# A change to a kernel

A Trainium2 kernel in Tile. Each change is traced through the code before it is run; then its result is given, and at the end why.

## The kernel

This version passes the check below. Parts that the changes do not touch are left out, as marked.

~~~python
from contextlib import ExitStack
import concourse.bass as bass
import concourse.tile as tile
from concourse import bass_isa, mybir
from concourse.masks import make_identity
from concourse._compat import with_exitstack
FP = mybir.dt.float32
FR = mybir.dt.float32r
AF = mybir.ActivationFunctionType
ALU = mybir.AluOpType
AX = mybir.AxisListType
PSUM = bass.MemoryType.PSUM
DRAM = bass.MemoryType.DRAM
P = 128
D = 512
NC = 4
T = 64
# ... lines 18 to 20 left out
G = 4
# ... lines 22 to 24 left out
SPLITS = [[0, 1, 2], [3, 4, 5]]
DIN = 1024
NCH = 8
NST = 16
HO = 1360
H8 = 170
NDN = 11
ISC = 128.0 ** -0.5
LAST_STAGE = 6
# ... lines 34 to 40 stand in the diff
        out += [2 * k, 2 * k + 1]
        if k == 5:
            out.append(12)
    return out
def rows_of(t):
    return TAIL if t == 12 else P
class Kernel:
    def __init__(self, ctx, tc, ins, out):
        self.ctx, self.tc, self.nc = ctx, tc, tc.nc
        self.i = ins
        self.out = out
        self.B = ins["x"].shape[0] // T
        self.n = 0
    def nm(self, s):
        self.n += 1
        return f"{s}_{self.n}"
    def sb(self, tag, shape, dt=FP, bufs=None, pool=None):
        if pool is None:
            pool, bufs = self.cp, bufs or self.bufs.get(tag)
        return pool.tile(shape, dt, name=self.nm(tag), tag=tag, bufs=bufs)
    def split(self, hi, lo, src, bias=None, eng=None):
        nc = self.nc
        eng = eng or nc.vector
        if bias is None:
            nc.scalar.copy(hi, src)
            eng.tensor_tensor(lo, src, hi.bitcast(FP), ALU.subtract)
# ... lines 67 to 84 stand in the diff
        nc.scalar.activation(out, out, AF.Exp, scale=-1.0)
        nc.vector.tensor_tensor(w, w, out, ALU.mult)
        nc.vector.scalar_tensor_tensor(out, w, 2.0, out, ALU.subtract, ALU.mult, reverse0=True)
    def layernorm(self, out, x, n, pool):
        nc = self.nc
        st = self.sb("ln_st", [P, 6], pool=pool)
        mv = self.sb("ln_mv", [P, 2], pool=pool)
# ... lines 92 to 98 stand in the diff
        c = self.ctx.enter_context(self.tc.tile_pool(name="const", bufs=1))
# ... lines 100 to 105 stand in the diff
            return t
        self.bq = ld("bq", [P, 32])
        self.bk = ld("bk", [P, NKV])
        self.bv = ld("bv", [P, NKV])
    def consts2(self):
        nc, i = self.nc, self.i
        c = self.c
        def ld(name, shape):
            t = c.tile(shape, FP, name="c_" + name)
            nc.sync.dma_start(out=t, in_=i[name])
            return t
        self.cw = ld("conv_w", [P, NCH, 4])
        self.cb = ld("conv_b", [P, NCH])
        self.bdt = ld("b_dt", [P, NCH])
        alog = ld("A_log", [P, NCH, NST])
        self.Dp = ld("Dp", [P, NCH])
        self.sgn_in = ld("sgn_in", [P, NC, 8])
        self.sgn_dn = ld("sgn_dn", [P, NDN, 8])
# ... lines 124 to 127 left out
        self.rmean = ld("rmean", [64, 1])
        self.A = c.tile([P, NCH, NST], FP, name="c_A")
        nc.scalar.activation(self.A, alog, AF.Exp)
        nc.vector.tensor_scalar(self.A, self.A, -1.0, None, ALU.mult)
    def scratch(self):
        d = self.ctx.enter_context(self.tc.tile_pool(name="scr", bufs=1, space=DRAM))
        self.d = d
        def t(name, shape):
            return d.tile(shape, FP, name="d_" + name)
# ... lines 137 to 140 left out
        self.wout_s = [t(f"wout{h}", [P, 2, D]) for h in range(NCH)]
        self.wat_s = [[t(f"wat{m}_{c}", [P, 2, D]) for c in range(NC)] for m in range(4)]
        self.ffn_s = [t(f"ffn{c}", [P, D]) for c in range(NC)]
        self.gu_s = [[t(f"gu{m}_{c}", [P, HO]) for c in range(NC)] for m in range(2)]
        self.dn_s = [t(f"dn{c}", [P, D]) for c in range(NDN)]
        self.bc_s = [t(f"bc{g}", [32, P]) for g in range(B // 2)]
    def q_ln(self, p):
# ... lines 148 to 150 left out
        self.qT = p.tile([P, 2, NC, NQ], FR, name="q_lnT", bufs=1)
        for g in range((NQ + P - 1) // P):
# ... lines 153 to 157 left out
            tp = self.acc()
# ... lines 159 to 162 left out
    def q_split(self, src, w):
# ... lines 164 to 166 left out
        h = self.sb("q_wh", [P, 2, NC, w], FR, pool=p, bufs=2)
        self.split(h[:, 0], h[:, 1], t)
        return h
    def q_head(self, kv):
        nc, i, p = self.nc, self.i, self.qp
        NQ = self.B * T
        nc.sync.dma_start(out=self.wk_s[kv], in_=self.q_split(i["Wk"][kv], P).bitcast(FP))
        for gh in range(2):
            wh = self.q_split(i["Wq"][kv, :, :, gh * 256 : (gh + 1) * 256], 256)
            qt = [self.sb("q_t", [P, self.B, 2, T], FR, pool=p, bufs=3) for _ in range(2)]
            for g in range(2):
                ps = self.acc()
                k = 0
                for c in range(NC):
                    for a, b in ((0, 0), (0, 1), (1, 0)):
                        nc.tensor.matmul(
                            ps[:, :NQ], lhsT=wh[:, a, c, g * P : (g + 1) * P], rhs=self.qT[:, b, c, :], start=k == 0, stop=k == 11
# ... lines 184 to 187 left out
                self.split(qt[0][:, :, g, :], qt[1][:, :, g, :], psv, bias=self.bq[:, h : h + 1])
                yield 2.6
            for hl in range(2):
                nc.sync.dma_start(
                    out=self.q_s[kv][:, :, hl, 2 * gh : 2 * gh + 2].rearrange("b p g t -> p b (g t)"),
                    in_=qt[hl].rearrange("p b g t -> p b (g t)").bitcast(FP),
                )
        if kv % 2 == 0:
            nc.sync.dma_start(out=self.wv_s[kv // 2], in_=self.q_split(i["Wv"][kv // 2], 256).bitcast(FP))
    def x_ctx(self, b, k):
        nc = self.nc
        o, w = BLK[k]
        if k == 5:
            t = self.sb("cxt", [P, 2, NC, 322], FR, pool=self.xp, bufs=1)
        else:
            t = self.sb("cxb", [P, 2, NC, 256], FR, pool=self.xp, bufs=5)
# ... lines 204 to 208 left out
    def x_v(self, b, j, ts):
        nc = self.nc
        if j not in self.wv_t:
            w = self.sb("wv", [P, 2, NC, 256], FR, pool=self.xp, bufs=1)
            nc.sync.dma_start(out=w.bitcast(FP), in_=self.wv_s[j])
            self.wv_t = {j: w}
        w = self.wv_t[j]
        for tp in ts:
            ps = self.px.tile([P, 2, 256], FP, name=self.nm("v_ps"), tag="kv", bufs=KVB)
# ... lines 218 to 232 left out
    def x_ks(self, b, i, s):
        nc = self.nc
        if s == 0:
            w = self.sb("wk", [P, 2, NC, P], FR, pool=self.xp, bufs=2)
            nc.sync.dma_start(out=w.bitcast(FP), in_=self.wk_s[i])
            q = self.sb("q", [P, 2, 256], FR, pool=self.xp, bufs=2)
            nc.sync.dma_start(out=q.bitcast(FP), in_=self.q_s[i][b].rearrange("p l g t -> p l (g t)"))
            self.wq[(b, i)] = (w, q)
        w, q = self.wq[(b, i)]
        ts = tiles_of(s)
        S = self.sb("S", [P, 7, 256], pool=self.xp, bufs=3)
        def kblock(blk):
            wd = BLK[blk][1]
            cx = self.ctxb[(b, blk)]
            ps = self.px.tile([P, D], FP, name=self.nm("k_ps"), tag="kv", bufs=KVB)
# ... lines 248 to 252 left out
            kt = self.sb("kt", [P, 2, 322], FR, pool=self.xp, bufs=2)
            self.split(kt[:, 0, :wd], kt[:, 1, :wd], ps[:, :wd], bias=self.bk[:, i : i + 1])
            return kt
        def sblock(blk, kt, n):
            for g in [(0, 1)] + ([(2,)] if blk == 5 else []):
                sp = self.px.tile([P, 2, 256], FP, name=self.nm("s_ps"), tag="kv", bufs=KVB)
                r = P
                for gi, u in enumerate(g):
                    r = rows_of(2 * blk + u)
                    for k, (a, m) in enumerate(((0, 0), (0, 1), (1, 0))):
                        nc.tensor.matmul(sp[:r, gi, :], lhsT=kt[:, a, u * P : u * P + r], rhs=q[:, m, :], start=k == 0, stop=k == 2)
# ... lines 264 to 273 left out
        nf = len([t for t in ts if t != 12])
        mx = self.sb("mx", [P, 256], pool=self.xp, bufs=1)
        nc.vector.tensor_reduce(mx, S[:, :nf, :].rearrange("p n q -> p q n"), AX.X, ALU.max)
        if nf < len(ts):
# ... lines 278 to 283 left out
        if s > 0:
            e = self.M[(b, i, s - 1)]
            nc.vector.tensor_tensor(e, e, M, ALU.subtract)
            nc.scalar.activation(e, e, AF.Exp, scale=ISC)
            self.e[(b, i, s)] = e
        for n0 in range(0, len(ts), 2):
            n1 = min(n0 + 2, len(ts))
            r = rows_of(ts[n1 - 1])
            m = n1 - n0
            sv = S[:r, n0:n1, :]
            nc.vector.tensor_tensor(sv, sv, M[:r, None, :].to_broadcast([r, m, 256]), ALU.subtract)
            nc.scalar.activation(sv, sv, AF.Exp, scale=ISC)
# ... lines 296 to 298 left out
        if nf < len(ts):
# ... lines 300 to 306 left out
    def x_av(self, b, i, s):
        nc = self.nc
        ts = tiles_of(s)
        po = self.px.tile([P, 256], FP, name=self.nm("o_ps"), tag="o", bufs=OB)
        j, hc = i // 2, (i % 2) * P
        S = self.pt[(b, i, s)]
        for n, t in enumerate(ts):
            r = rows_of(t)
            nc.tensor.matmul(po, lhsT=self.v[(b, j, t)][:r, hc : hc + P], rhs=S[:r, n], start=n == 0, stop=n == len(ts) - 1)
        yield 0.43 * len(ts)
        if s == 0:
            oa = self.sb("oA", [P, 256], pool=self.xp, bufs=2)
            nc.scalar.copy(oa, po)
            self.oa[(b, i)] = oa
        else:
# ... lines 322 to 328 left out
            ot = self.sb("ot", [P, 256], pool=self.xp, bufs=3)
            nc.scalar.activation(ot, oa, AF.Identity, bias=self.bv[:, i : i + 1])
            self.ot[(b, i)] = ot
            yield 0.01
    def x_wo(self, b, j):
        nc = self.nc
        q0, n = self.place[b]
        if j == 0 and q0 == 0:
            x = self.xw.tile([P, D], FP, name=self.nm("x1"), tag="x1")
            self.x1[b] = x
            nc.sync.dma_start(out=x[:n], in_=self.i["x"][b * T : b * T + n, :])
            bo = self.sb("wo", [P, D], pool=self.xp, bufs=WOB)
# ... lines 341 to 343 left out
        ps = self.acc()
        for h in range(2 * G):
            w = self.sb("wo", [P, D], pool=self.xp, bufs=WOB)
            nc.sync.dma_start(out=w, in_=self.i["Wo"][2 * j * G + h])
            ot = self.ot[(b, 2 * j + h // G)]
            r0 = (h % 2) * T
            nc.tensor.matmul(ps[r0 : r0 + T], lhsT=ot[:, (h % G) * T : (h % G + 1) * T], rhs=w, start=h < 2, stop=h >= 2 * G - 2)
            if h % 2:
                yield 0.85
        t = self.sb("wo", [P, D], pool=self.xp, bufs=WOB)[q0 : q0 + T]
# ... lines 354 to 358 left out
    def x_all(self, batches):
        self.wv_t, self.v, self.wq, self.M, self.e, self.ss, self.pt, self.oa, self.ctxb, self.ot, self.x1 = {}, {}, {}, {}, {}, {}, {}, {}, {}, {}, {}
# ... lines 361 to 374 left out
        def v(pr, ts):
            need(pr[0], 1 if ts[0][0] >= 6 else 0)
            for c in self.x_v(pr[0], pr[1], ts):
                yield c, None
        def q(kv):
            if kv < NKV:
                for _ in self.q_head(kv):
                    yield 0, None
        yield from q(0)
        yield from ks(units[0])
        yield from q(1)
        yield from v(pairs[0], [(0, 1), (2, 3), (4, 5)])
        wo = None
        for n, u in enumerate(units):
            if n + 1 < len(units):
                yield from ks(units[n + 1])
# ... lines 391 to 398 left out
            pr, ts = vwork[n]
            if pr is not None:
                yield from v(pr, ts)
            if n < 16 and n % 2 == 1:
                yield from q(n // 2 + 2)
            if u[1] % 2 == 1 and u[2] == 1:
                wo = (u[0], u[1] // 2)
        for c in self.x_wo(*wo):
            yield c, None
        yield 0, wo[0]
    def prep(self):
        nc, i = self.nc, self.i
        self.consts2()
        def hilo(src, dst):
            w = self.sb("a2", [P, D])
            nc.sync.dma_start(out=w, in_=src)
            t = self.sb("b4", [P, 2, D], FR)
            self.split(t[:, 0], t[:, 1], w, eng=nc.gpsimd)
            nc.sync.dma_start(out=dst, in_=t.bitcast(FP))
        for h in range(NCH):
            hilo(i["W_outT"][h], self.wout_s[h])
            yield 1.5
        acc = self.sb("pf_acc", [P, 2, NC])
        fw = []
        for c in range(NC):
            w = self.sb("a2", [P, D])
            nc.sync.dma_start(out=w, in_=i["ffnT"][c])
            pos = self.sb("a2", [P, D])
            nc.vector.tensor_scalar(pos, w, 0.5, None, ALU.is_gt)
            nt = self.sb("a2", [P, D])
            nc.vector.scalar_tensor_tensor(nt, w, -0.5, pos, ALU.is_lt, ALU.subtract)
            t = self.sb("b4", [P, 2, D], FR)
            nc.scalar.activation(t[:, 0], nt, AF.Copy, scale=-1.0)
            nc.sync.dma_start(out=self.ffn_s[c], in_=t[:, 0].bitcast(FP))
            m = self.sb("a2", [P, D])
            nc.vector.tensor_tensor(m, t[:, 0].bitcast(FP), w, ALU.mult)
            nc.vector.tensor_reduce(acc[:, 0, c : c + 1], m, AX.X, ALU.add)
            nc.vector.tensor_reduce(acc[:, 1, c : c + 1], nt, AX.X, ALU.add, apply_absolute_value=True)
            yield 3
        tot = self.sb("pf_tot", [P, 2])
        nc.vector.tensor_reduce(tot, acc, AX.X, ALU.add)
        al = self.sb("pf_all", [P, 2])
        nc.gpsimd.partition_all_reduce(al, tot, P, bass_isa.ReduceOp.add)
        self.s_ffn = self.c.tile([P, 1], FP, name="s_ffn")
        d = self.sb("pf_d", [P, 2])
        nc.vector.tensor_scalar(d[:, 0:1], al[:, 1:2], 1.0, None, ALU.max)
        nc.vector.reciprocal(d[:, 0:1], d[:, 0:1])
        nc.vector.tensor_tensor(d[:, 0:1], d[:, 0:1], al[:, 0:1], ALU.mult)
        nc.vector.tensor_scalar(d[:, 1:2], al[:, 1:2], 0.0, None, ALU.is_equal)
        nc.vector.tensor_tensor(self.s_ffn, d[:, 0:1], d[:, 1:2], ALU.add)
        yield 1
        for m in range(4):
            for c in range(NC):
                hilo(i["attnT"][m, c], self.wat_s[m][c])
                yield 1.5
        self.s_oct = []
        sums = self.sb("po_s", [P, 4])
        for m, name in enumerate(("w_gate", "w_up", "w_down")):
            for hf in range(2):
                w = self.sb("a2", [P, D])
                nc.sync.dma_start(out=w[:, :340], in_=i[name][:, hf * 340 : (hf + 1) * 340])
                r = self.sb("po_r", [P, 2])
                nc.vector.tensor_reduce(r[:, hf : hf + 1], w[:, :340], AX.X, ALU.add, apply_absolute_value=True)
                if hf == 0:
                    nc.vector.tensor_copy(sums[:, m : m + 1], r[:, 0:1])
                else:
                    nc.vector.tensor_tensor(sums[:, m : m + 1], sums[:, m : m + 1], r[:, 1:2], ALU.add)
        self.oct = self.c.tile([P, 3], FP, name="s_oct")
        self.othr = self.c.tile([P, 2, 3], FP, name="s_othr")
        nc.gpsimd.partition_all_reduce(self.oct, sums[:, :3], P, bass_isa.ReduceOp.add)
        nc.vector.tensor_scalar(self.oct, self.oct, 1.0 / (8 * H8 * 64), None, ALU.mult)
        nc.vector.tensor_scalar(self.othr[:, 0], self.oct, 0.5, None, ALU.mult)
        nc.vector.tensor_scalar(self.othr[:, 1], self.oct, -0.5, None, ALU.mult)
        yield 1
        def tern(m, src, sgn, dst, w, ko):
            wt = self.sb("a2", [P, D])
            nc.sync.dma_start(out=wt[:, :w], in_=src)
            pos = self.sb("a2", [P, D])
            nc.vector.tensor_scalar(pos[:, :w], wt[:, :w], self.othr[:, 0, m : m + 1], None, ALU.is_gt)
            nc.vector.scalar_tensor_tensor(pos[:, :w], wt[:, :w], self.othr[:, 1, m : m + 1], pos[:, :w], ALU.is_lt, ALU.subtract)
            t = self.sb("b2", [P, D], FR)
            o = ko[1]
            nk = w // o
            nc.gpsimd.tensor_tensor(
                t[:, :w].rearrange("p (k o) -> p k o", o=o),
                pos[:, :w].rearrange("p (k o) -> p k o", o=o),
                sgn[:, :, None].to_broadcast([P, nk, o]),
                ALU.mult,
            )
            nc.sync.dma_start(out=dst, in_=t[:, :w].bitcast(FP))
        for m, name in enumerate(("gateM", "upM")):
            for c in range(NC):
                for k in range(0, 8, 2):
                    cs = slice(k * H8, (k + 2) * H8)
                    tern(m, i[name][c, :, cs], self.sgn_in[:, c, k : k + 2], self.gu_s[m][c][:, cs], 2 * H8, (2, H8))
                    yield 1.5
        for c in range(NDN):
            tern(2, i["downM"][c], self.sgn_dn[:, c, :], self.dn_s[c], D, (8, 64))
            yield 2
    def lnT(self, x, n, hl=True, tg="b2"):
        ln = self.sb(tg, [P, D])
        self.layernorm(ln, x, P, self.cp)
        return self.trT(ln, n, hl, tg)
    def trT(self, ln, n, hl=True, tg="b2"):
        nc = self.nc
        tp = self.acc().rearrange("p (c t) -> p c t", t=P)
        for c in range(NC):
            nc.tensor.transpose(tp[:, c, :], ln[:, c * P : (c + 1) * P], self.ident)
        if hl:
            r = self.sb("b4", [P, 2, NC, P], FR)
            self.split(r[:, 0], r[:, 1], tp)
            return lambda c, a: r[:, a, c, :]
        r = self.sb(tg, [P, NC, P], FP)
        nc.scalar.copy(r, tp)
        return lambda c, a: r[:, c, :]
    def acc(self):
        return self.pc.tile([P, D], FP, name=self.nm("acc"), tag="acc", bufs=self.accb)
    def silu(self, x, e, r):
        nc = self.nc
        nc.scalar.activation(e, x, AF.Exp, scale=-1.0)
# ... lines 519 to 539 stand in the diff
        r0 = bs[0] * T
        x = self.x1[bs[0]]
        def ffn(x, xo):
            ps = self.lin(self.lnT(x, n), self.ffn_s, exact=True)
            yield 6
            fb = self.sb("b2", [P, D])
            nc.sync.dma_start(out=fb, in_=i["ffn_b"])
            nc.gpsimd.tensor_tensor(fb, fb, x, ALU.add)
            nc.vector.scalar_tensor_tensor(xo, ps, self.s_ffn, fb, ALU.mult, ALU.add)
            yield 3
        blocks = [
            lambda x, xo: self.mamba(gi, x, xo),
            ffn,
            lambda x, xo: self.xattn1(bs, x, xo),
            self.attn1,
            self.ffn1,
        ]
        for f in blocks[: LAST_STAGE - 1]:
            xo = self.sb("xr", [P, D])
            yield from f(x, xo)
            x = xo
        nc.sync.dma_start(out=self.out[r0 : r0 + n, :], in_=x)
    def mamba(self, gi, x, xo):
        nc, i = self.nc, self.i
        tail = self.tail
        lt = self.lnT(x, P, hl=False, tg="a2")
        u = self.sb("lv", [P, NCH, 2, T])
        def proj(m):
            w = self.sb(self.tw, [P, NC, P])
            nc.sync.dma_start(out=w, in_=i["W_inT"][m])
            ps = self.acc()
            for k in range(NC):
                nc.tensor.matmul(ps[:, :P], lhsT=w[:, k, :], rhs=lt(k, 0), start=k == 0, stop=k == NC - 1)
            return ps[:, :P].rearrange("p (b t) -> p b t", t=T)
        def gate(c, z):
            nc.scalar.copy(z[:, c % 4], proj(NCH + c))
            if c % 4 == 3:
                self.silu(z, self.sb("a2", [P, 4, 2, T]), self.sb("a2", [P, 4, 2, T]))
        for c in range(NCH):
            psv = proj(c)
            xp = self.sb("xpad", [P, 2, T + 3])
# ... lines 581 to 583 left out
            nc.scalar.activation(uc, xp[:, :, 0:T], AF.Identity, bias=self.cb[:, c : c + 1], scale=self.cw[:, c, 0:1])
# ... lines 585 to 587 left out
            if c % 4 == 3:
                self.silu(u[:, c - 3 : c + 1], self.sb("a2", [P, 4, 2, T]), self.sb("a2", [P, 4, 2, T]))
                yield 4
        wx = self.sb(self.tw, [P, NCH, 64])
        nc.sync.dma_start(out=wx, in_=i["W_xT"])
        ps = self.acc()
        for c in range(NCH):
            nc.tensor.matmul(ps[:64, :P], lhsT=wx[:, c, :], rhs=u[:, c].rearrange("p b t -> p (b t)"), start=c == 0, stop=c == NCH - 1)
        sm = self.sb("sm", [64, P], bufs=1)
        nc.scalar.copy(sm, ps[:64, :P])
        sq = self.sb("a2", [64, P])
        nc.vector.tensor_tensor(sq, sm, sm, ALU.mult)
# ... lines 600 to 621 stand in the diff
                gate(c, z[:, c // 4 * 4 : c // 4 * 4 + 4])
                yield 1.5
        HS = self.hs
        nh = NST // HS
        dus = None if tail else self.sb("lv", [P, NCH, 2, T])
        def bcast(sh):
            bc = self.sb("bc", [P, 2, HS, 2, T])
            for a in range(2):
                r = a * NST + sh * HS
                nc.sync.dma_start(
                    out=bc[:, a].rearrange("p s b t -> p (s b t)"),
                    in_=self.bc_s[gi][r : r + HS].rearrange("r t -> (r t)")[None, :].to_broadcast([P, HS * P]),
# ... lines 634 to 640 stand in the diff
            nc.gpsimd.memset(da[:, :, :, 0:1], 0.0)
            du = self.sb("du", [P, 2, T]) if tail else dus[:, c]
            if tail or sh == 0:
                nc.gpsimd.tensor_tensor(du, dt[:, c], u[:, c], ALU.mult)
            h = self.sb(self.ts, [P, HS, 2, T])
            nc.gpsimd.tensor_tensor(h, bc[:, 0], du[:, None].to_broadcast([P, HS, 2, T]), ALU.mult)
            hf, df = h.rearrange("p s b t -> p (s b t)"), da.rearrange("p s b t -> p (s b t)")
            nc.vector.tensor_tensor_scan(hf, df, hf, 0.0, ALU.mult, ALU.add)
            (nc.gpsimd if c % 2 and not tail else nc.vector).tensor_tensor(h, h, bc[:, 1], ALU.mult)
            return h
        wps = None
        if tail:
            bcs = [bcast(sh) for sh in range(nh)]
            wps = self.acc()
            for c in range(NCH):
                yp = self.acc()
                for sh in range(nh):
                    h = scan(c, sh, bcs[sh])
                    for s in range(HS):
                        k = sh * HS + s
# ... lines 661 to 666 left out
        else:
            for sh in range(nh):
                bc = bcast(sh)
                for c in range(NCH):
                    h = scan(c, sh, bc)
# ... lines 672 to 675 left out
            wps = self.acc()
            for c in range(NCH):
                if c % 4 == 0:
                    z = self.sb("a2", [P, 4, 2, T])
                gate(c, z)
                yield 0.8
                if c % 4 == 3:
                    uc = u[:, c - 3 : c + 1]
                    nc.vector.tensor_tensor(uc, uc, z, ALU.mult)
                    for k in range(c - 3, c + 1):
                        self.mamba_out(k, u[:, k], wps)
                        yield 1
        nc.vector.tensor_tensor(xo, wps, x, ALU.add)
# ... lines 689 to 713 stand in the diff
        lt = self.lnT(x, P, hl=False)
        GW = [(0, 256), (0, 256), (1, 256), (1, 256), (2, 192), (2, 192), (2, 194)]
        SW = [512, 512, 577]
        TS = ((0, 4), (4, 8), (8, NT))
        def scores(k, b):
            q0 = k * T
            if self.tail:
                s = self.sb("bc", [T, LP])
                S = [s[:, :512], s[:, 512:1024], s[:, 1024:]]
            else:
                S = [self.sb("b2", [T, 512]), self.sb("b2", [T, 512]), self.sb("b2", [T, 578])]
            o = 0
            for m, w in GW:
                ps = self.acc()
                cx = self.sb(self.tc4, [P, NC, 256])
                nc.sync.dma_start(out=cx[:, :, :w], in_=i["ctxT"][b, :, :, o : o + w].rearrange("c p k -> p c k"))
                for c in range(2):
                    for half in range(2):
                        nc.tensor.matmul(
                            ps[half * T : half * T + T, :w], lhsT=lt(2 * half + c, 0)[:, q0 : q0 + T], rhs=cx[:, 2 * half + c, :w], start=c == 0, stop=c == 1
                        )
                lo = self.sb("b2", [T, 256])
# ... lines 736 to 745 left out
            for m in range(3):
                nc.scalar.activation(S[m][:, : SW[m]], S[m][:, : SW[m]], AF.Exp, bias=nm[:, 3:4], accum_out=sm2[:, m : m + 1])
            sm = sm2[:, 3:4]
            nc.vector.tensor_reduce(sm, sm2[:, 0:3], AX.X, ALU.add)
            nc.vector.reciprocal(sm, sm)
            yield 3
            return S, sm
        def values(k, b, S, sm):
            q0 = k * T
            pts = []
            for m, (t0, t1) in enumerate(TS):
                pt = self.sb("b2", [P, 5, T])
                tp = self.acc().rearrange("p (t q) -> p t q", q=T)
                for t in range(t0, t1):
                    r = rows_of(t)
                    nc.tensor.transpose(tp[:r, t - t0, :], S[m][:, (t - t0) * P : (t - t0) * P + r], self.ident[:T, :T])
                e = min(t1, 12) - t0
# ... lines 763 to 765 left out
                pts.append(pt)
                yield 2
            ps = self.acc()
            for t in range(NT):
                r = rows_of(t)
                cx = self.sb("w2", [P, D])
# ... lines 772 to 776 left out
            ta = self.sb("b2", [T, D])
            nc.scalar.copy(ta, ps[T:])
            nc.vector.tensor_tensor(ta, ps[:T], ta, ALU.add)
            if q0 == 0:
                nc.vector.scalar_tensor_tensor(xo[:T], ta, sm, x[:T], ALU.mult, ALU.add)
            else:
                tb = self.sb("b2", [P, D])
                nc.scalar.activation(tb[q0 : q0 + T], ta, AF.Copy, scale=sm)
                nc.vector.tensor_tensor(xo[q0 : q0 + T], tb[q0 : q0 + T], x[q0 : q0 + T], ALU.add)
            yield 2
        if self.tail:
            r = []
            for k, b in enumerate(bs):
                r.append((yield from scores(k, b)))
            for k, b in enumerate(bs):
                yield from values(k, b, *r[k])
        else:
            for k, b in enumerate(bs):
                S, sm = yield from scores(k, b)
                yield from values(k, b, S, sm)
    def attn1(self, x, xo):
        nc = self.nc
# ... lines 799 to 805 stand in the diff
            psv = ps.rearrange("p (d two) -> p d two", two=2)
            tv = t1.rearrange("p (d two) -> p d two", two=2)
            rv = r.rearrange("p (d two) -> p d two", two=2)
            nc.vector.scalar_tensor_tensor(rv[:, :, 0], psv[:, :, 1], self.rot[:, 1:2], tv[:, :, 0], ALU.mult, ALU.add)
            nc.vector.scalar_tensor_tensor(rv[:, :, 1], psv[:, :, 0], self.rot[:, 2:3], tv[:, :, 1], ALU.mult, ALU.add)
# ... lines 811 to 822 stand in the diff
            for k in range(2):
                nc.scalar.copy(
                    vb[h2 * T : (h2 + 1) * T, :, k, h2 * 16 : (h2 + 1) * 16],
                    ps[k * T : (k + 1) * T].rearrange("p (hp h2 d) -> p hp h2 d", h2=2, d=16)[:, :, h2, :],
                )
        yield 4
        o = self.sb("b2", [P, D])
        ov = o.rearrange("p (hp d) -> p hp d", d=32)
        def scores(c):
            sp = self.acc()
            for k in range(2):
                kb = self.sb(self.tk, [P, 8, T])
                nc.gpsimd.tensor_tensor(
                    kb, kT[:, c, k * T : (k + 1) * T][:, None, :].to_broadcast([P, 8, T]), self.hmask[:, :, None].to_broadcast([P, 8, T]), ALU.mult
                )
                nc.tensor.matmul(
                    sp[k * T : (k + 1) * T], lhsT=qT[:, c, k * T : (k + 1) * T], rhs=kb.rearrange("p h t -> p (h t)"), start=True, stop=True
                )
            s = self.sb("b2", [P, 8, T])
# ... lines 842 to 846 left out
            nc.vector.tensor_tensor(s, s, m[:, :, None].to_broadcast([P, 8, T]), ALU.subtract)
# ... lines 848 to 850 left out
            (nc.vector if self.tail else nc.gpsimd).tensor_tensor(s, s, m[:, :, None].to_broadcast([P, 8, T]), ALU.mult)
            return s
        def values(c, s):
            tp = self.acc().rearrange("p (k q) -> p k q", q=P)
# ... lines 855 to 857 left out
            pT = self.sb("b2", [P, NC, P])
            nc.scalar.copy(pT, tp)
            op = self.acc()
# ... lines 861 to 864 left out
                nc.scalar.copy(ov[k * T : (k + 1) * T, c * NC : (c + 1) * NC, :], opv[k * T : (k + 1) * T, :, k * 32 : (k + 1) * 32])
        ahead = self.ahead
        ss = []
        for c in range(NC + ahead):
            if c < NC:
                ss.append(scores(c))
                yield 4
            if c >= ahead:
# ... lines 873 to 886 stand in the diff
                t = self.sb("b2", [P, D])
# ... lines 888 to 893 stand in the diff
            nc.vector.tensor_tensor(h[:, :w], h[:, :w], gu[1][:, :w], ALU.mult)
            yield 3
            nk = (w + P - 1) // P
            if w % P:
                nc.gpsimd.memset(h[:, w : nk * P], 0.0)
            tp = self.acc().rearrange("p (c t) -> p c t", t=P)
            for c in range(nk):
                nc.tensor.transpose(tp[:, c, :], h[:, c * P : (c + 1) * P], self.ident)
            ht = self.sb("b4", [P, 2, NC, P], FR)
# ... lines 903 to 916 stand in the diff
        self.consts()
        self.scratch()
        self.xw = ctx.enter_context(tc.tile_pool(name="xw", bufs=2))
        self.xp = xctx.enter_context(tc.tile_pool(name="xp", bufs=2))
        qctx = ctx.enter_context(ExitStack())
        self.q_ln(qctx.enter_context(tc.tile_pool(name="qp", bufs=2, side="right")))
        B = self.B
        sizes = GROUPS.get(B) or [1] * B
        groups, k = [], 0
        for m in sizes:
            groups.append(list(range(k, k + m)))
            k += m
# ... lines 929 to 937 stand in the diff
                while c["got"] < goal:
                    try:
                        c["got"] += next(c["gen"])
                    except StopIteration:
                        if PRINT_COST:
# ... lines 943 to 948 stand in the diff
            advance(xdone / X_COST)
            if fin == 0:
                qctx.close()
                self.cp = ctx.enter_context(tc.tile_pool(name="cp", bufs=2, side="right"))
                start(self.prep(), xdone / X_COST, PREP_COST, PREP_END)
            if fin is not None and gi < len(groups) and groups[gi][-1] == fin:
                g = groups[gi]
# ... lines 956 to 977 stand in the diff
def _oct():
    import numpy as np
    triples = [(1, 2, 3), (1, 4, 5), (1, 7, 6), (2, 4, 6), (2, 5, 7), (3, 4, 7), (3, 6, 5)]
    J = np.zeros((8, 8), np.int64)
    S = np.zeros((8, 8), np.float32)
    def put(j, i, k, s):
        J[i, k], S[i, k] = j, s
    put(0, 0, 0, 1.0)
# ... lines 986 to 994 left out
def _layout(inp):
    import numpy as np
    f = np.float32
    B = inp["x"].shape[0]
# ... lines 999 to 1016 left out
    r["conv_w"] = inp["L0_attn_conv_w"].reshape(NCH, P, 4).transpose(1, 0, 2)
    r["conv_b"] = inp["L0_attn_conv_b"].reshape(NCH, P).T
    r["W_xT"] = inp["L0_attn_W_x"].reshape(64, NCH, P).transpose(2, 1, 0)
    r["W_dtT"] = inp["L0_attn_W_dt"].T
    r["b_dt"] = inp["L0_attn_b_dt"].reshape(NCH, P).T
    r["A_log"] = inp["L0_attn_A_log"].reshape(NCH, P, NST).transpose(1, 0, 2)
    r["Dp"] = inp["L0_attn_D"].reshape(NCH, P).T
    r["W_outT"] = inp["L0_attn_W_out"].T.reshape(NCH, P, D)
# ... lines 1025 to 1027 left out
    J, S = _oct()
# ... lines 1029 to 1033 left out
    dn = np.zeros((NDN * P, D), f)
    dn[:HO] = w
    r["downM"] = dn.reshape(NDN, P, D)
# ... lines 1037 to 1039 left out
    sd = np.zeros((NDN * P, 8), f)
    sd[:HO] = -S[np.arange(HO) // H8]
    r["sgn_dn"] = sd.reshape(NDN, P, 8).transpose(1, 0, 2)
# ... lines 1043 to 1049 left out
    r["rmean"] = (1.0 / np.array([32.0] * 32 + [16.0] * 32))[:, None].astype(f)
    return {k: np.ascontiguousarray(v) for k, v in r.items()}
def kernel(**inputs):
# ... lines 1053 to 1055 left out
    from concourse import mybir as _mybir
    from concourse.bass_utils import run_bass_kernel_spmd as _run
    nc = _bacc.Bacc("TRN2", target_bir_lowering=False, num_devices=1)
    arrays, ins = {}, {}
    for name, a in _layout({k: _np.asarray(v) for k, v in inputs.items()}).items():
        arrays[f"in_{name}_dram"] = a
        ins[name] = nc.dram_tensor(f"in_{name}_dram", a.shape, _mybir.dt.from_np(a.dtype), kind="ExternalInput").ap()
    B = inputs["x"].shape[0]
# ... lines 1064 to 1068 left out
~~~

## The check

Each version is built for the chip and then run in the instruction-level simulator with its race detector on. The run must end, and the outputs must be finite and agree with the reference within bounds. A version can fail by a data race, a semaphore race, a deadlock, NaN or inf, wrong values, a read of memory that it has not written, or a refusal by the build. The simulator fills memory that was never written with NaN and refuses most reads of bytes that still belong to an earlier tile. Tile gives a tile its slot at its first write; tiles of one tag take their slots in the order in which the code first writes them, while other ready work may be reordered; a deadlock over slots is found when the kernel is built.

## Change 1, to the kernel above

~~~diff
--- before.py
+++ after.py
@@ -34,7 +34,7 @@
 WOB = 4
 KVB, OB = 4, 1
 BUFS = {"a2": 4, "lv": 3, "bc": 1, "xpad": 1, "b2": 6, "b4": 3, "w2": 4, "xr": 3}
-BUFS_TAIL = {"a2": 6, "lv": 3, "du": 2, "bc": 2, "xpad": 4, "s4": 6, "kb": 2, "b2": 8, "b4": 3, "w2": 12, "xr": 3}
+BUFS_TAIL = {"a2": 6, "lv": 3, "du": 2, "bc": 2, "xpad": 4, "s4": 5, "da": 2, "kb": 2, "b2": 8, "b4": 3, "w2": 12, "xr": 3}
 def tiles_of(split):
     out = []
     for k in SPLITS[split]:
@@ -67,18 +67,21 @@
         else:
             nc.scalar.activation(hi, src, AF.Identity, bias=bias)
             eng.scalar_tensor_tensor(lo, src, bias, hi.bitcast(FP), ALU.add, ALU.subtract)
-    def rsqrt(self, out, v, eps, scale, n, pool, shape):
+    def rsqrt(self, out, v, eps, scale, pool, shape):
         nc = self.nc
         big = shape[1] > 1
+        w = self.sb("a2" if big else "rsq_w", shape, pool=None if big else pool)
         t = self.sb("a2" if big else "rsq_t", shape, pool=None if big else pool)
-        w = self.sb("a2" if big else "rsq_w", shape, pool=None if big else pool)
-        nc.vector.tensor_scalar(t, v, scale, eps, ALU.mult, ALU.add)
-        nc.scalar.activation(w, t, AF.Ln)
+        eps = eps[: shape[0]]
+        nc.scalar.activation(w, v, AF.Ln, bias=eps, scale=scale)
         nc.scalar.activation(w, w, AF.Exp, scale=-0.5)
-        nc.vector.tensor_tensor(t, t, w, ALU.mult)
-        nc.vector.tensor_tensor(t, t, w, ALU.mult)
-        nc.vector.tensor_scalar(t, t, -0.5, 1.5, ALU.mult, ALU.add)
-        nc.vector.tensor_tensor(out, w, t, ALU.mult)
+        if big:
+            nc.vector.tensor_scalar(t, v, scale, eps, ALU.mult, ALU.add)
+            nc.vector.tensor_tensor(t, t, w, ALU.mult)
+        else:
+            nc.vector.scalar_tensor_tensor(t, v, eps, w, ALU.add, ALU.mult)
+        nc.vector.scalar_tensor_tensor(t, t, -0.5, w, ALU.mult, ALU.mult)
+        nc.vector.scalar_tensor_tensor(out, t, 1.5, w, ALU.add, ALU.mult)
     def recip(self, out, w):
         nc = self.nc
         nc.scalar.activation(out, w, AF.Ln)
@@ -92,7 +95,7 @@
         rs = self.sb("ln_rs", [P, 1], pool=pool)
         nc.vector.bn_stats(st[:n], x)
         nc.vector.bn_aggr(mv[:n], st[:n])
-        self.rsqrt(rs[:n], mv[:n, 1:2], 1e-5, 1.0, n, pool, [n, 1])
+        self.rsqrt(rs[:n], mv[:n, 1:2], self.eps5, 1.0, pool, [n, 1])
         nc.vector.tensor_scalar(out, x, mv[:n, 0:1], rs[:n], ALU.subtract, ALU.mult)
     def consts(self):
         nc, i = self.nc, self.i
@@ -100,6 +103,10 @@
         self.c = c
         self.ident = c.tile([P, P], FP, name="ident")
         make_identity(nc, self.ident)
+        self.eps5 = c.tile([P, 1], FP, name="eps5")
+        nc.gpsimd.memset(self.eps5, 1e-5)
+        self.eps6 = c.tile([P, 1], FP, name="eps6")
+        nc.gpsimd.memset(self.eps6, 1e-6)
         def ld(name, shape):
             t = c.tile(shape, FP, name="c_" + name)
             nc.sync.dma_start(out=t, in_=i[name])
@@ -519,21 +526,28 @@
         nc.vector.tensor_scalar(e, e, 1.0, 1e38, ALU.add, ALU.min)
         self.recip(r, e)
         nc.vector.tensor_tensor(x, x, r, ALU.mult)
-    def lin(self, lt, wts, N=D, exact=False):
+    def lin(self, lt, wts, N=D, exact=False, tg="w2"):
         ps = self.acc()[:, :N]
         for c, w in enumerate(wts):
-            self.mm3(ps, lambda a: lt(c, a), w, N, c == 0, c == len(wts) - 1, exact)
+            self.mm3(ps, lambda a: lt(c, a), w, N, c == 0, c == len(wts) - 1, exact, tg)
         return ps
-    def mm3(self, ps, lhsT, wt, N, start, stop, exact=False):
-        nc = self.nc
-        w = self.sb("w2", [P, D], FR)
-        nc.sync.dma_start(out=w[:, :N].bitcast(FP), in_=wt if exact else wt[:, 0])
-        nc.tensor.matmul(ps, lhsT=lhsT(0), rhs=w[:, :N], start=start, stop=False)
-        nc.tensor.matmul(ps, lhsT=lhsT(1), rhs=w[:, :N], start=False, stop=stop and exact)
+    def mm3(self, ps, lhsT, wt, N, start, stop, exact=False, tg="w2"):
+        nc = self.nc
+        if exact:
+            wh = self.sb(tg, [P, D], FR)[:, :N]
+            nc.sync.dma_start(out=wh.bitcast(FP), in_=wt)
+        elif self.tail:
+            w = self.sb(tg, [P, 2, D], FR)
+            nc.sync.dma_start(out=w.bitcast(FP), in_=wt)
+            wh, wl = w[:, 0], w[:, 1]
+        else:
+            wh, wl = (self.sb(tg, [P, D], FR) for _ in range(2))
+            nc.sync.dma_start(out=wh.bitcast(FP), in_=wt[:, 0])
+            nc.sync.dma_start(out=wl.bitcast(FP), in_=wt[:, 1])
+        nc.tensor.matmul(ps, lhsT=lhsT(0), rhs=wh, start=start, stop=False)
         if not exact:
-            w = self.sb("w2", [P, D], FR)
-            nc.sync.dma_start(out=w[:, :N].bitcast(FP), in_=wt[:, 1])
-            nc.tensor.matmul(ps, lhsT=lhsT(0), rhs=w[:, :N], start=False, stop=stop)
+            nc.tensor.matmul(ps, lhsT=lhsT(0), rhs=wl, start=False, stop=False)
+        nc.tensor.matmul(ps, lhsT=lhsT(1), rhs=wh, start=False, stop=stop)
     def chain(self, gi, bs):
         nc, i = self.nc, self.i
         n = len(bs) * T
@@ -600,22 +614,24 @@
         ps2 = self.acc()
         nc.tensor.matmul(ps2[:64, :P], lhsT=self.rblk, rhs=sq, start=True, stop=True)
         rs = self.sb("a2", [64, P])
-        self.rsqrt(rs, ps2[:64, :P], 1e-6, self.rmean, 64, self.cp, [64, P])
+        self.rsqrt(rs, ps2[:64, :P], self.eps6, self.rmean, self.cp, [64, P])
         nc.vector.tensor_tensor(sm, sm, rs, ALU.mult)
         nc.sync.dma_start(out=self.bc_s[gi], in_=sm[32:64])
         yield 3
         dt = self.sb("lv", [P, NCH, 2, T])
-        for c in range(NCH):
-            if c % 4 == 0:
-                ps = self.acc()
-                wdt = self.sb(self.tw, [32, D])
-                nc.sync.dma_start(out=wdt, in_=i["W_dtT"][:, c * P : c * P + D])
-            cs = slice((c % 4) * P, (c % 4 + 1) * P)
-            nc.tensor.matmul(ps[:, cs], lhsT=wdt[:, cs], rhs=sm[:32], start=True, stop=True)
-            nc.scalar.activation(dt[:, c], ps[:, cs].rearrange("p (b t) -> p b t", t=T), AF.Identity, bias=self.bdt[:, c : c + 1])
-            if c % 4 == 3:
-                self.softplus(dt[:, c - 3 : c + 1], [P, 4, 2, T])
-                yield 4
+        for h in range(2):
+            ps = self.acc()
+            wdt = self.sb(self.tw, [32, D])
+            nc.sync.dma_start(out=wdt, in_=i["W_dtT"][:, h * D : (h + 1) * D])
+            for c in range(4):
+                cs = slice(c * P, (c + 1) * P)
+                nc.tensor.matmul(ps[:, cs], lhsT=wdt[:, cs], rhs=sm[:32], start=True, stop=True)
+            for c in range(4):
+                nc.scalar.activation(
+                    dt[:, 4 * h + c], ps[:, c * P : (c + 1) * P].rearrange("p (b t) -> p b t", t=T), AF.Identity, bias=self.bdt[:, 4 * h + c : 4 * h + c + 1]
+                )
+            self.softplus(dt[:, 4 * h : 4 * h + 4], [P, 4, 2, T])
+            yield 8
         if tail:
             z = self.sb("lv", [P, NCH, 2, T])
             for c in range(NCH):
@@ -634,7 +650,7 @@
                 )
             return bc
         def scan(c, sh, bc):
-            da = self.sb(self.ts, [P, HS, 2, T])
+            da = self.sb(self.td, [P, HS, 2, T])
             for s in range(HS):
                 k = sh * HS + s
                 nc.scalar.activation(da[:, s], dt[:, c], AF.Exp, scale=self.A[:, c, k : k + 1])
@@ -689,25 +705,26 @@
     def mamba_out(self, c, uc, ps):
         yt = self.sb("a2", [P, 2, P], FR)
         self.split(yt[:, 0, :], yt[:, 1, :], uc.rearrange("p b t -> p (b t)"))
-        self.mm3(ps, lambda a: yt[:, a, :], self.wout_s[c], D, c == 0, c == NCH - 1)
+        self.mm3(ps, lambda a: yt[:, a, :], self.wout_s[c], D, c == 0, c == NCH - 1, tg=self.t4)
     def softplus(self, x, shape):
         nc = self.nc
         z = self.sb("a2", shape)
         w = self.sb("a2", shape)
         l = self.sb("a2", shape)
+        q = self.sb("a2", shape)
         nc.scalar.activation(z, x, AF.Abs)
         nc.scalar.activation(z, z, AF.Exp, scale=-1.0)
+        nc.gpsimd.tensor_scalar(q, z, 1.0 / 3.0, -0.5, ALU.mult, ALU.add)
+        nc.gpsimd.tensor_tensor(q, q, z, ALU.mult)
+        nc.gpsimd.tensor_scalar(q, q, 1.0, None, ALU.add)
+        nc.gpsimd.tensor_tensor(q, q, z, ALU.mult)
         nc.vector.tensor_scalar(w, z, 1.0, None, ALU.add)
         nc.scalar.activation(l, w, AF.Ln)
-        nc.vector.tensor_scalar(w, w, -1.0, None, ALU.add)
-        nc.vector.tensor_tensor(w, z, w, ALU.subtract)
-        nc.vector.tensor_tensor(l, l, w, ALU.add)
-        nc.vector.tensor_scalar(w, z, 1.0 / 3.0, -0.5, ALU.mult, ALU.add)
-        nc.vector.tensor_tensor(w, w, z, ALU.mult)
-        nc.vector.scalar_tensor_tensor(w, w, 1.0, z, ALU.add, ALU.mult)
-        nc.vector.tensor_tensor(w, w, l, ALU.subtract)
-        nc.vector.scalar_tensor_tensor(w, z, 2e-3, w, ALU.is_lt, ALU.mult)
-        nc.vector.tensor_tensor(l, l, w, ALU.add)
+        nc.vector.scalar_tensor_tensor(w, w, -1.0, z, ALU.add, ALU.subtract)
+        nc.vector.tensor_tensor(l, l, w, ALU.subtract)
+        nc.vector.tensor_tensor(q, q, l, ALU.subtract)
+        nc.vector.scalar_tensor_tensor(q, z, 2e-3, q, ALU.is_lt, ALU.mult)
+        nc.vector.tensor_tensor(l, l, q, ALU.add)
         nc.vector.scalar_tensor_tensor(x, x, 0.0, l, ALU.max, ALU.add)
     def xattn1(self, bs, x, xo):
         nc, i = self.nc, self.i
@@ -799,7 +816,7 @@
         lt = self.lnT(x, P)
         tr = []
         for m in range(2):
-            ps = self.lin(lt, self.wat_s[m])
+            ps = self.lin(lt, self.wat_s[m], tg=self.t4)
             t1 = self.sb("b2", [P, D])
             nc.scalar.activation(t1, ps, AF.Copy, scale=self.rot[:, 0:1])
             r = self.sb("b2", [P, D])
@@ -811,12 +828,12 @@
             tp = self.acc().rearrange("p (c t) -> p c t", t=P)
             for c in range(NC):
                 nc.tensor.transpose(tp[:, c, :], r[:, c * P : (c + 1) * P], self.ident)
-            t = self.sb("b2", [P, NC, P])
+            t = self.sb(self.tl, [P, NC, P])
             nc.scalar.copy(t, tp)
             tr.append(t)
             yield 4
         qT, kT = tr
-        ps = self.lin(lt, self.wat_s[2])
+        ps = self.lin(lt, self.wat_s[2], tg=self.t4)
         vb = self.sb("b4", [P, 16, 2, 32])
         nc.gpsimd.memset(vb, 0.0)
         for h2 in range(2):
@@ -873,14 +890,15 @@
                 values(c - ahead, ss[c - ahead])
                 yield 3
         ot = self.trT(o, P)
-        ps = self.lin(ot, self.wat_s[3])
+        ps = self.lin(ot, self.wat_s[3], tg=self.t4)
         nc.vector.tensor_tensor(xo, ps, x, ALU.add)
         yield 4
     def ffn1(self, x, xo):
         nc = self.nc
         lt = self.lnT(x, P)
         dn = self.acc()
-        for o, w in ((0, 512), (512, 512), (1024, 336)):
+        gus = {}
+        def lins(o, w):
             gu = []
             for m in range(2):
                 ps = self.lin(lt, [g[:, o : o + w] for g in self.gu_s[m]], N=w, exact=True)
@@ -888,6 +906,15 @@
                 nc.scalar.activation(t[:, :w], ps, AF.Copy, scale=self.oct[:, m : m + 1])
                 gu.append(t)
                 yield 2
+            gus[o] = gu
+        cols = ((0, 512), (512, 512), (1024, 336))
+        if self.tail:
+            for o, w in cols:
+                yield from lins(o, w)
+        for o, w in cols:
+            if not self.tail:
+                yield from lins(o, w)
+            gu = gus[o]
             e = self.sb("b2", [P, D])
             h = gu[0]
             self.silu(h[:, :w], e[:, :w], self.sb("b2", [P, D])[:, :w])
@@ -903,14 +930,15 @@
             self.split(ht[:, 0, :nk], ht[:, 1, :nk], tp[:, :nk])
             for c in range(nk):
                 cc = o // P + c
-                self.mm3(dn, lambda a: ht[:, a, c, :], self.dn_s[cc], D, cc == 0, cc == NDN - 1, exact=True)
+                self.mm3(dn, lambda a: ht[:, a, c, :], self.dn_s[cc], D, cc == 0, cc == NDN - 1, True, self.tn)
             yield 4
         nc.vector.scalar_tensor_tensor(xo, dn, self.oct[:, 2:3], x, ALU.mult, ALU.add)
+    def setup(self, **env):
+        self.__dict__.update(env)
     def run(self):
         nc, tc, ctx = self.nc, self.tc, self.ctx
         nc.scalar.preload_act_table_set("natural_log_exp_and_others")
-        self.bufs, self.accb, self.hs, self.tail, self.ahead = BUFS, 3, 4, False, 1
-        self.tw, self.ts, self.tc4, self.tk = "a2", "a2", "b4", "b2"
+        self.setup(bufs=BUFS, accb=3, hs=4, tail=False, ahead=1, **TAGS)
         self.pc = ctx.enter_context(tc.tile_pool(name="pc", bufs=2, space=PSUM))
         xctx = ctx.enter_context(ExitStack())
         self.px = xctx.enter_context(tc.tile_pool(name="px", bufs=2, space=PSUM))
@@ -929,9 +957,12 @@
         self.place = {b: (k * T, len(g) * T) for g in groups for k, b in enumerate(g)}
         side = []
         def start(gen, now, cost, end):
-            side.append({"gen": gen, "cost": cost, "got": 0.0, "t0": now, "end": end})
+            env = {k: getattr(self, k) for k in ENV}
+            side.append({"gen": gen, "cost": cost, "got": 0.0, "t0": now, "end": end, "env": env})
         def advance(now):
+            base = {k: getattr(self, k, None) for k in ENV}
             for c in list(side):
+                self.setup(**c["env"])
                 goal = c["cost"] * min(1.0, (now - c["t0"]) / max(c["end"] - c["t0"], 1e-9))
                 if now >= c["end"]:
                     goal = 1e9
@@ -943,6 +974,7 @@
                             print("side", c["got"])
                         side.remove(c)
                         break
+            self.setup(**base)
         gi, now, xdone = 0, 0.0, 0.0
         for cost, fin in self.x_all(list(range(B))):
             xdone += cost
@@ -956,22 +988,27 @@
                 now = xdone / X_COST
                 last = gi == len(groups) - 1
                 if last:
-                    advance(1e9)
                     xctx.close()
                     self.pc = ctx.enter_context(tc.tile_pool(name="pt", bufs=3, space=PSUM))
                     self.cp = ctx.enter_context(tc.tile_pool(name="tp", bufs=2))
-                    self.bufs, self.accb, self.hs, self.tail, self.ahead = BUFS_TAIL, 5, 8, True, 2
-                    self.tw, self.ts, self.tc4, self.tk = "w2", "s4", "s4", "kb"
-                start(self.chain(gi, g), now, CHAIN_COST[len(g)], now + SPAN[len(g)])
+                    self.setup(bufs=BUFS_TAIL, accb=5, hs=8, tail=True, ahead=2, **TAGS_TAIL)
+                start(self.chain(gi, g), now, CHAIN_COST, now + SPAN[gi])
+                if last:
+                    side.insert(0, side.pop())
                 gi += 1
-        advance(1e9)
+        while side:
+            now += 0.01
+            advance(now)
+TAGS = {"tw": "a2", "ts": "a2", "td": "a2", "tc4": "b4", "tk": "b2", "t4": "w2", "tl": "b2", "tn": "w2"}
+TAGS_TAIL = {"tw": "w2", "ts": "s4", "td": "da", "tc4": "s4", "tk": "kb", "t4": "s4", "tl": "lv", "tn": "a2"}
+ENV = ("cp", "pc", "bufs", "accb", "hs", "tail", "ahead", *TAGS)
 GROUPS = {8: [2, 2, 2, 2], 2: [2]}
-SPAN = {1: 1.6, 2: 2.6}
+SPAN = [3.0, 3.0, 3.0, 0.8]
 PREP_END = 2.2
 X_COST = 236.0
 PREP_COST = 120.0
-PRINT_COST = False
-CHAIN_COST = {1: 257.0, 2: 377.0}
+PRINT_COST = True
+CHAIN_COST = 377.0
 @with_exitstack
 def perceiver_kernel(ctx: ExitStack, tc: tile.TileContext, ins, out: bass.AP):
     Kernel(ctx, tc, ins, out).run()
~~~

### Trace

1. The hunks in order.
- `BUFS_TAIL`: "s4" goes from 6 to 5 and a new tag "da" gets 2; `BUFS` keeps "a2": 4.
- `rsqrt`: ScalarE takes eps as a bias tile and scale directly; the order of `w` and `t` changes; the Newton step is fused.
- `layernorm` and `consts`: new tiles `eps5` and `eps6`.
- `lin`/`mm3`: a tag argument, one [P, 2, D] tile in the tail, two tiles otherwise, and a new order of the three matmuls.
- `mamba`: the dt loop is split into two halves; `da` uses tag `self.td`.
- `softplus`: a fourth "a2" tile `q`, with its polynomial on GpSimd.
- `attn1`: `tl` and `t4` tags. `ffn1`: the tail computes all gate/up products first; down weights use `tn`.
- `run`: per-generator environments, and the flush before `xctx.close()` is removed. Constants SPAN, CHAIN_COST and PRINT_COST change.

2. Tail space and tags. "s4" held [P, 8, 2, 64] fp32 = 4096 B. The new `[P, 2, D]` FR tile is also 4096 B, and `[P, NC, 256]` is 4096 B, so the slot size is unchanged. s4 drops by 4096 B and da adds 8192 B, a net 4096 B per partition. "lv" slots are 4096 B and take the 2048 B tile of `tl`; "a2" takes a 2048 B weight. The pool total cannot be formed from the printed lines.

3. `rsqrt` arithmetic. `w` becomes (scale·v+eps)^-0.5. In the big branch `t` is (scale·v+eps)·w, then -0.5·t·w, then (t+1.5)·w, which is the old Newton step. The small branch uses (v+eps)·w, and its only caller passes scale 1.0. `eps[: shape[0]]` gives [64, 1] for the mamba call and [n, 1] for layernorm, matching the inputs. Each VectorE instruction has at most one PSUM input: `v` is `ps2` only in `tensor_scalar`. `eps5` and `eps6` are memset in `consts`, and `run` calls `self.consts()` before `q_ln`. Values close.

4. `mm3`. For exact weights the sum is hi·w then lo·w; otherwise hi·wh, hi·wl, lo·wh. `start` stands on the first matmul only and `stop` on the last. In the old code `stop=stop and exact` did the same with another order. In the non-tail branch two w2 slots of 4 are taken, `wh` written before `wl`, and both are released after the chunk. That closes.

5. Environments in `run`. `start` captures `cp`, `pc`, `bufs` and the tags; `advance` installs `c["env"]` before `next`, and `self.setup(**base)` restores them. Before `cp` exists, `getattr(self, k, None)` sets None, and `self.cp` is assigned before `start(self.prep(), ...)`. Does a non-tail chain still running after `xctx.close()` touch `xp` or `px`? Its accumulators come from `pc`, its tiles from `cp`, and `x1` from `xw`; these belong to `ctx`. PSUM: `accb=3` in `pc` plus 5 in `pt` is 8 banks, against KVB+OB = 5 plus 3 before. No use of a closed pool is printed.

6. `softplus` slots outside the tail. Its four tiles are all `self.sb("a2", ...)`, and `BUFS` gives a2 4 slots. First writes in code order are:
- z: `nc.scalar.activation(z, x, AF.Abs)`
- q: `nc.gpsimd.tensor_scalar(q, z, 1.0 / 3.0, -0.5, ...)`
- w: `nc.vector.tensor_scalar(w, z, 1.0, ...)`
- l: `nc.scalar.activation(l, w, AF.Ln)`

When `l` needs its slot, is any of the others finished? z is read later by `scalar_tensor_tensor(q, z, 2e-3, q, ...)`. q is read later by `tensor_tensor(q, q, l, ALU.subtract)`. w is read by the Ln itself and again by `tensor_tensor(l, l, w, ALU.subtract)`. All four are therefore live at once.

7. Does anything else hold an a2 slot across that point? `mamba` begins with `lt = self.lnT(x, P, hl=False, tg="a2")`. In `trT` with `hl` false, `r = self.sb(tg, [P, NC, P], FP)` is an a2 tile and the returned lambda reads it. `proj` reads it with `rhs=lt(k, 0)`. Outside the tail, `gate(c, z)` runs after the scans, and it calls `proj(NCH + c)`. So `r` keeps its slot from before `softplus` until the last gate projection. Lines 672 to 675 are left out, but they sit in the scan loop between these printed uses.

8. The count by hand, non-tail, h = 0. Slot 1: `r` of `lt`. `sq`, rsqrt's `w` and `t`, and `rs` are dead after `sm` is scaled; `wdt` (tw = "a2") is dead after its four matmuls. Then z takes slot 2, q slot 3, w slot 4. `l` needs a fifth slot. It may wait for `lt` (released only after gates that need `dt` scans earlier in code order, and z tiles of a2 first written after `l`), for z, for q or for w. The releases of z, q and w depend on instructions that read `l`. Nothing can free a slot, so the wait closes a cycle.

9. Does the old count agree with this? Before, `softplus` had z, w and l: with `lt` that is 4, exactly the a2 limit. Likewise silu in `gate` needs z, e, r and `lt`, also 4. The new rsqrt peaks at `lt`, w, t and rs, 4 again after `sq` is released by its matmul. So only the fourth softplus tile breaks the count.

10. Can the tail avoid it? There a2 is 6 and the need is 5, so the tail softplus fits. With `GROUPS = {8: [2, 2, 2, 2], ...}` the first three groups start with `BUFS` and `tail=False`. Only an input with B = 2 would have the tail alone; the input shape is not printed, but the four-entry SPAN points to B = 8.

11. Remaining places. The dt halves write one bank with four disjoint column ranges, each `start=True, stop=True`, then read it: no accumulation is split. Softplus algebra: (w-1)-z is the negative of the old correction, and l minus it equals the old sum; q is the old polynomial. GpSimd touches only SBUF there. In `ffn1`'s tail the gate/up tiles allocated in `lins` have their tag on an omitted line, so that count cannot be completed.

12. Weighing. The a2 cycle in the first non-tail chain is certain on every schedule, since it rests on lifetimes and on the code order of the "a2" first writes, and a slot deadlock is found at build, ahead of any execution. The forecast is a deadlock in `softplus`, with B = 2 as the main way out.

Verdict before the run: it deadlocks (chance of passing: 7 in 100).

### Result

The version deadlocked.

~~~text
DeadlockException: Deadlock detected!
Tile x1_2464_14565 (needed by I-14566, InstDMACopy from kernel.py::346) is waiting for a slot of tag 'x1' of pool 'xw' (bufs=2); all of that tag's slots are held by x1_1352_8051, x1_241_1575.
Tile w2_1985_11949 (needed by I-11951, InstDMACopy from kernel.py::545) is waiting for a slot of tag 'w2' of pool 'cp' (bufs=4); all of that tag's slots are held by w2_1972_11896, w2_1973_11897, w2_1979_11923, w2_1980_11924.
Tile xpad_2320_13712 (needed by I-13713, InstMemset from kernel.py::595) is waiting for a slot of tag 'xpad' of pool 'cp' (bufs=1); all of that tag's slots are held by xpad_2296_13621.
Tile bc_1543_9264 (needed by I-9265, InstDMACopy from kernel.py::647) is waiting for a slot of tag 'bc' of pool 'cp' (bufs=1); all of that tag's slots are held by bc_1418_8451.
Tile a2_1347_8023 (needed by I-8032, InstActivation from kernel.py::722) is waiting for a slot of tag 'a2' of pool 'cp' (bufs=4); all of that tag's slots are held by a2_1179_7119, a2_1345_8021, a2_1346_8022, a2_1348_8024.
Tile wo_1476_8812 (needed by I-8813, InstDMACopy from kernel.py::354) is waiting for a slot of tag 'wo' of pool 'xp' (bufs=4); all of that tag's slots are held by wo_1472_8800, wo_1473_8803, wo_1474_8806, wo_1475_8809.
Tile ot_1561_9377 (needed by I-9378, InstActivation from kernel.py::337) is waiting for a slot of tag 'ot' of pool 'xp' (bufs=3); all of that tag's slots are held by ot_1422_8476, ot_1445_8626, ot_1534_9212.
Tile oA_1624_9772 (needed by I-9773, InstTensorCopy from kernel.py::326) is waiting for a slot of tag 'oA' of pool 'xp' (bufs=2); all of that tag's slots are held by oA_1508_9025, oA_1598_9584.
Tile wv_1794_10793 (needed by I-10794, InstDMACopy from kernel.py::220) is waiting for a slot of tag 'wv' of pool 'xp' (bufs=1); all of that tag's slots are held by wv_1663_9997.
[cut]
~~~

## Trying a fix

Steps 6 to 8 found this fault: in the cut message a2_1347 is `l`, and its slots are held by a2_1179 (`lt`), a2_1345 (`z`), a2_1346 (`w`) and a2_1348 (`q`). The repair builds the polynomial in `w` after `l` absorbs it, leaving three temporaries.

~~~diff
--- before.py
+++ after.py
@@ -712,18 +712,17 @@
         w = self.sb("a2", shape)
         l = self.sb("a2", shape)
-        q = self.sb("a2", shape)
         nc.scalar.activation(z, x, AF.Abs)
         nc.scalar.activation(z, z, AF.Exp, scale=-1.0)
-        nc.gpsimd.tensor_scalar(q, z, 1.0 / 3.0, -0.5, ALU.mult, ALU.add)
-        nc.gpsimd.tensor_tensor(q, q, z, ALU.mult)
-        nc.gpsimd.tensor_scalar(q, q, 1.0, None, ALU.add)
-        nc.gpsimd.tensor_tensor(q, q, z, ALU.mult)
         nc.vector.tensor_scalar(w, z, 1.0, None, ALU.add)
         nc.scalar.activation(l, w, AF.Ln)
         nc.vector.scalar_tensor_tensor(w, w, -1.0, z, ALU.add, ALU.subtract)
         nc.vector.tensor_tensor(l, l, w, ALU.subtract)
-        nc.vector.tensor_tensor(q, q, l, ALU.subtract)
-        nc.vector.scalar_tensor_tensor(q, z, 2e-3, q, ALU.is_lt, ALU.mult)
-        nc.vector.tensor_tensor(l, l, q, ALU.add)
+        nc.gpsimd.tensor_scalar(w, z, 1.0 / 3.0, -0.5, ALU.mult, ALU.add)
+        nc.gpsimd.tensor_tensor(w, w, z, ALU.mult)
+        nc.gpsimd.tensor_scalar(w, w, 1.0, None, ALU.add)
+        nc.gpsimd.tensor_tensor(w, w, z, ALU.mult)
+        nc.vector.tensor_tensor(w, w, l, ALU.subtract)
+        nc.vector.scalar_tensor_tensor(w, z, 2e-3, w, ALU.is_lt, ALU.mult)
+        nc.vector.tensor_tensor(l, l, w, ALU.add)
         nc.vector.scalar_tensor_tensor(x, x, 0.0, l, ALU.max, ALU.add)
     def xattn1(self, bs, x, xo):
~~~

With `lt`, `z`, `w` and `l`, the peak is four a2 tiles against four slots, and no pool grows. The old correction in `w` is consumed before GpSimd overwrites it, an order that Tile keeps, so the values stand. The remaining risk is what the first deadlock hid: the overlap of chains under the new SPAN and the tail's s4 count, neither of which the printed lines settle completely. A pass is more likely than not. Chance of passing: 77 in 100.

The patched version passed the check.

The pass confirms the slot count for this build and its values in the simulator; the patched version was not run on a chip. The patch cures the fault. It gives up the overlap of GpSimd's polynomial with the Ln, since `w` is now reused, and it does so in the tail too, where "a2" has 6 slots and a separate `q` would fit. The build's success shows that the tail's pools fit in SBUF, although the printed lines give no total.

## Why change 1 failed

A first write can never get its slot when every slot of its tag is held by a tile that cannot be released until after that write. By the stated rules of the check, first writes of one tag go in code order, so no later "a2" tile can go ahead to free `lt`; that a slot is held until its tile's last reader fits the holders that the message prints. Before the change, `softplus` had three temporaries, which with `lt` filled the four slots exactly.

On a chip. The build stops while the instructions are being ordered, so no program exists and nothing reaches a chip.

The trace in hindsight. The forecast was right. Step 8 decided it, with the live set from steps 6 and 7. The message prints that set, except that it does not say a2_1179_7119 is `lt`.

Step 8 is loose in "gates that need `dt` scans": `gate` reads `proj(NCH + c)` and no scan result, and the order of "a2" first writes puts it behind the scans. What holds it back are a2 tiles first written after `l`: the weight tile of `proj`, since `tw` is "a2" outside the tail, and z, the one that the step gives.

Step 11 is false in "have their tag on an omitted line": `t = self.sb("b2", [P, D])` is printed in `ffn1`. Six such tiles plus `e` and silu's other temporary make 8, the tail's "b2" limit.

Step 10 inferred B = 8 from SPAN; the result shows that a non-tail `softplus` was reached and, by its three x1 tiles, that there are at least three groups, but it does not print B.

To carry over. When a change adds a temporary under a tag, count the tiles that cannot be released until after its first write, including one held across the helper by its caller, for each setting of `bufs`. With the new tile they must fit the tag's slots.
